# A change to a kernel

A Trainium2 kernel in Tile for eight cores. Each change is traced through the code before it is run; then its result is given, and at the end why.

## The inputs

From the reference program:

~~~python
kernel_name = 'mk_adaln_d1_jaxref_r8_ed7e6e'
~~~

The reference program's inputs, by name, type and shape, before any split over the cores:

~~~text
L0_attn_x: bfloat16 [16, 512, 128]
L0_attn_norm_g: bfloat16 [128]
L0_attn_norm_b: bfloat16 [128]
L0_attn_f_Win: bfloat16 [512, 128]
L0_attn_f_convw: bfloat16 [256, 1, 4]
L0_attn_f_convb: bfloat16 [256]
L0_attn_f_Wx: bfloat16 [40, 256]
L0_attn_f_Wdt: bfloat16 [256, 8]
L0_attn_f_bdt: bfloat16 [256]
L0_attn_f_Alog: bfloat16 [256, 16]
L0_attn_f_D: bfloat16 [256]
L0_attn_f_Wout: bfloat16 [128, 256]
L0_attn_b_Win: bfloat16 [512, 128]
L0_attn_b_convw: bfloat16 [256, 1, 4]
L0_attn_b_convb: bfloat16 [256]
L0_attn_b_Wx: bfloat16 [40, 256]
L0_attn_b_Wdt: bfloat16 [256, 8]
L0_attn_b_bdt: bfloat16 [256]
L0_attn_b_Alog: bfloat16 [256, 16]
L0_attn_b_D: bfloat16 [256]
L0_attn_b_Wout: bfloat16 [128, 256]
L0_ffn_gate_w: bfloat16 [128, 8]
L0_ffn_ew1: bfloat16 [8, 128, 256]
L0_ffn_ew2: bfloat16 [8, 128, 256]
L0_ffn_ew3: bfloat16 [8, 256, 128]
L0_ffn_sw1: bfloat16 [128, 256]
L0_ffn_sw2: bfloat16 [128, 256]
L0_ffn_sw3: bfloat16 [256, 128]
L0_c: bfloat16 [16, 128]
L0_wmod: bfloat16 [128, 768]
~~~

## The kernel

This version passes the check below.

~~~python
import concourse.bass as bass
import concourse.tile as tile
from concourse import mybir
F32 = mybir.dt.float32
BF = mybir.dt.bfloat16
ALU = mybir.AluOpType
ACT = mybir.ActivationFunctionType
ET = mybir.EngineType
PSUM = bass.MemoryType.PSUM
SH = ("core_a", "core_b", "hbm")
DIRS = ("f", "b")
LA = 12
NH = 3
def input_shard_spec():
    return {"L0_attn_x": (SH, None, None), "L0_c": (SH, None)}
def kernel(tc, ins, outs):
    with (
        tc.tile_pool(name="cst", bufs=1) as cst,
        tc.tile_pool(name="wk", bufs=2) as wk,
        tc.tile_pool(name="pb", bufs=3, space=PSUM) as pbp,
        tc.tile_pool(name="py", bufs=2, space=PSUM) as pyp,
        tc.tile_pool(name="pa", bufs=1, space=PSUM) as pap,
        tc.tile_pool(name="pm", bufs=2, space=PSUM) as pmp,
        tc.tile_pool(name="dr", bufs=1, space=bass.MemoryType.DRAM) as drp,
        tc.manual_schedule(engines={ET.Activation, ET.DVE, ET.Pool, ET.PE}),
    ):
        body(tc, ins, outs, cst, wk, pbp, pyp, pap, pmp, drp)
def body(tc, ins, outs, cst, wk, pbp, pyp, pap, pmp, drp):
    nc = tc.nc
    out = outs[0]
    nd = ins["L0_attn_x"]
    V, S, P, PE = nc.vector, nc.scalar, nc.gpsimd, nc.tensor
    def pm(dtype=F32, n=512):
        return pmp.tile([128, n], dtype, name="pm", tag="pm")
    def pb_(dtype=F32, n=512):
        return pbp.tile([128, n], dtype, name="pb", tag="pb")
    xs = [cst.tile([128, 4, 128], BF, name=f"xs{b}") for b in range(2)]
    def load_x(eng, b):
        eng.dma_start(xs[b][:].rearrange("p (c j) d -> p c j d", c=2), nd[b].rearrange("(c p j) d -> p c j d", c=2, p=128))
    cT = cst.tile([128, 2], BF, name="cT")
    nc.sync.dma_start(cT[:], ins["L0_c"][:, :].rearrange("b k -> k b"))
    load_x(nc.sync, 0)
    wmod = cst.tile([128, 768], BF, name="wmod")
    S.dma_start(wmod[:], ins["L0_wmod"][:, :])
    W = {}
    def load_w(eng, z):
        p = f"L0_attn_{z}_"
        w = W[z] = {}
        w["Win"] = cst.tile([128, 4, 128], BF, name=f"Win{z}")
        eng.dma_start(w["Win"][:], ins[p + "Win"][:, :].rearrange("(c e) d -> e c d", e=128))
        sm = w["sm"] = cst.tile([128, 2, 23], BF, name=f"sm{z}")
        eng.dma_start(sm[:, :, 0:4], ins[p + "convw"][:, :, :].rearrange("(h p) o j -> p h (o j)", p=128))
        eng.dma_start(sm[:, :, 4:5], ins[p + "convb"][:].rearrange("(h p o) -> p h o", p=128, o=1))
        w["Wx"] = cst.tile([40, 256], BF, name=f"Wx{z}")
        eng.dma_start(w["Wx"][:], ins[p + "Wx"][:, :])
        w["Wdt"] = cst.tile([128, 2, 8], BF, name=f"Wdt{z}")
        eng.dma_start(w["Wdt"][:], ins[p + "Wdt"][:, :].rearrange("(h p) r -> p h r", p=128))
        eng.dma_start(sm[:, :, 5:6], ins[p + "bdt"][:].rearrange("(h p o) -> p h o", p=128, o=1))
        eng.dma_start(sm[:, :, 6:7], ins[p + "D"][:].rearrange("(h p o) -> p h o", p=128, o=1))
        eng.dma_start(sm[:, :, 7:23], ins[p + "Alog"][:, :].rearrange("(h p) n -> p h n", p=128))
    ngb = cst.tile([128, 2], BF, name="ngb")
    load_w(nc.sync, "f")
    P.dma_start(ngb[:, 0:1], ins["L0_attn_norm_g"][:].rearrange("(p o) -> p o", o=1))
    P.dma_start(ngb[:, 1:2], ins["L0_attn_norm_b"][:].rearrange("(p o) -> p o", o=1))
    load_w(nc.sync, "b")
    load_x(nc.sync, 1)
    ones = cst.tile([128, 4], BF, name="ones")
    V.memset(ones[:], 1.0)
    one32 = cst.tile([128, 1], F32, name="one32")
    V.memset(one32[:], 1.0)
    idb = cst.tile([128, 128], BF, name="idb")
    idf = cst.tile([128, 128], F32, name="idf")
    def diag(o, i, n):
        P.affine_select(
            out=o, in_=i.unsqueeze(2).to_broadcast([128, n, 128]), pattern=[[0, n], [-1, 128]],
            base=0, channel_multiplier=1, compare_op=ALU.is_equal, fill=0.0)
    diag(idb[:].unsqueeze(1), ones[:, 0:1], 1)
    mhalf = cst.tile([128, 8], F32, name="mhalf")
    V.memset(mhalf[:], -0.5)
    ngf = cst.tile([128, 2], F32, name="ngf")
    xnT = [cst.tile([128, 518], BF, name=f"xnT{b}") for b in range(2)]
    for b in range(2):
        P.memset(xnT[b][:, 0:3], 0.0)
        P.memset(xnT[b][:, 515:518], 0.0)
    one_r = cst.tile([1, 128], BF, name="one_r")
    V.memset(one_r[:], 1.0)
    inc_r = cst.tile([1, 384], BF, name="inc_r")
    V.memset(inc_r[:], 0.0)
    V.memset(inc_r[:, 128:256], 1.0)
    sc = cst.tile([128, 2], F32, name="sc")
    S.activation(sc[:], mhalf[:, 0:2], ACT.Silu)
    S.activation(sc[:], cT[:], ACT.Silu)
    s2 = cst.tile([128, 2, 2], BF, name="s2")
    scb = [cst.tile([128, 2, 128], BF, name=f"scb{b}") for b in range(2)]
    mod = cst.tile([128, 2, 768], F32, name="mod")
    def mod_s():
        V.tensor_copy(s2[:, 0], sc[:])
        V.tensor_tensor(out=s2[:, 1], in0=sc[:], in1=s2[:, 0], op=ALU.subtract)
        for b in range(2):
            V.tensor_copy(scb[b][:], s2[:, :, b].unsqueeze(2).to_broadcast([128, 2, 128]))
    def mod_mm(b, q, pool=pm):
        ps = pool()
        PE.matmul(ps[:, 0:384], lhsT=one_r[:], rhs=inc_r[:], start=True, stop=False)
        for i in range(2):
            PE.matmul(ps[:, 0:384], lhsT=scb[b][:, i, :], rhs=wmod[:, q * 384:(q + 1) * 384], start=False, stop=(i == 1))
        S.activation(mod[:, b, q * 384:(q + 1) * 384], ps[:, 0:384], ACT.Copy)
    def M(b, i):
        return mod[:, b, i * 128:(i + 1) * 128]
    def bc4(b, i):
        return M(b, i).unsqueeze(1).to_broadcast([128, 4, 128])
    def gates():
        g = mod[:].rearrange("p b (i d) -> p b i d", i=6)[:, :, 2::3, :]
        sg = wk.tile([128, 2, 2, 128], F32, name="sg", tag="h2", bufs=1)
        ng = wk.tile([128, 2, 2, 128], F32, name="ng", tag="o1", bufs=1)
        V.tensor_scalar(out=sg[:], in0=g, scalar1=0.0, scalar2=2.0, op0=ALU.is_ge, op1=ALU.mult)
        V.tensor_scalar(out=ng[:], in0=g, scalar1=-1.0, scalar2=0.25, op0=ALU.mult, op1=ALU.max)
        V.tensor_tensor(out=ng[:], in0=ng[:], in1=g, op=ALU.max)
        V.scalar_tensor_tensor(out=g, in0=sg[:], scalar=-1.0, in1=ng[:], op0=ALU.add, op1=ALU.mult)
    def stats(src):
        st = wk.tile([128, 4, 6], F32, name="st")
        mv = wk.tile([128, 4, 2], F32, name="mv")
        rs = wk.tile([128, 4], F32, name="rs")
        for j in range(4):
            V.bn_stats(out=st[:, j, :], in_=src[:, j, :])
        for j in range(4):
            V.bn_aggr(out=mv[:, j, :], in_=st[:, j, :])
        V.tensor_scalar_add(rs[:], mv[:, :, 1], 1e-5)
        P.tensor_tensor(out=rs[:], in0=rs[:], in1=mhalf[:, 0:4], op=ALU.pow)
        return mv, rs
    def apply(dst, src, b, isc, ish, mv, rs):
        for j in range(4):
            V.scalar_tensor_tensor(out=dst[:, j, :], in0=src[:, j, :], scalar=mv[:, j, 0:1], in1=M(b, isc), op0=ALU.subtract, op1=ALU.mult)
        for j in range(4):
            V.scalar_tensor_tensor(out=dst[:, j, :], in0=dst[:, j, :], scalar=rs[:, j:j + 1], in1=M(b, ish), op0=ALU.mult, op1=ALU.add)
    xg = [cst.tile([128, 4, 128], F32, name=f"xg{b}") for b in range(2)]
    hs = {}
    sts = {}
    def norm1s(b):
        sts[b] = stats(xs[b])
    def norm1a(b):
        h = hs[b] = wk.tile([128, 4, 128], F32, name="h")
        apply(h, xs[b], b, 1, 0, *sts[b])
        sts[b] = stats(h)
    def norm2a(b):
        h = hs[b]
        xh = wk.tile([128, 4, 128], BF, name="xh", bufs=1)
        mv, rs = sts[b]
        for j in range(4):
            V.tensor_scalar(out=xh[:, j, :], in0=h[:, j, :], scalar1=mv[:, j, 0:1], scalar2=rs[:, j:j + 1], op0=ALU.subtract, op1=ALU.mult)
        sts[b, 0] = xh
    def norm2t(b):
        ps = sts[b, 1] = pm(BF)
        for j in range(4):
            PE.transpose(ps[:, j * 128:(j + 1) * 128], sts[b, 0][:, j, :], idb[:])
    def norm2b(b):
        S.activation(
            xnT[b][:, 3:515].rearrange("d (c p j) -> d c j p", c=2, j=2),
            sts[b, 1][:].rearrange("d (c j p) -> d c j p", c=2, j=2), ACT.Identity, scale=ngf[:, 0:1], bias=ngf[:, 1:2])
    def norm_x(b):
        V.tensor_tensor(out=xg[b][:], in0=hs[b][:], in1=bc4(b, 2), op=ALU.mult)
        V.tensor_tensor(out=xg[b][:], in0=xg[b][:], in1=xs[b][:], op=ALU.add)
    def prep_s(z):
        smf = W[z]["smf"] = cst.tile([128, 2, 23], F32, name=f"smf{z}")
        V.tensor_copy(smf[:, :, 0:5], W[z]["sm"][:, :, 0:5])
    def prep_s2(z):
        V.tensor_copy(W[z]["smf"][:, :, 5:23], W[z]["sm"][:, :, 5:23])
    def prep_d(z):
        w = W[z]
        for hf in range(2):
            dw = w["dw", hf] = wk.tile([128, 4, 128], BF, name="dw")
            diag(dw[:], w["smf"][:, hf, 0:4], 4)
    def prep_w(z):
        w = W[z]
        WT = w["WT"] = cst.tile([128, 2, 4, 128], BF, name=f"WT{z}")
        for hf in range(2):
            ps = pb_()
            for j in range(4):
                PE.matmul(ps[:, j * 128:(j + 1) * 128], lhsT=w["Win"][:, hf, :], rhs=w["dw", hf][:, j, :], start=True, stop=True)
            S.activation(WT[:, hf], ps[:].rearrange("p (j e) -> p j e", j=4), ACT.Copy)
    def prep_x(z):
        w = W[z]
        ps = pm(BF)
        for hf in range(2):
            PE.transpose(ps[:, hf * 40:(hf + 1) * 40], w["Wx"][:, hf * 128:(hf + 1) * 128], idb[0:40, 0:40])
        for hf in range(2):
            PE.transpose(ps[0:8, 128 + hf * 128:256 + hf * 128], w["Wdt"][:, hf, :], idb[:])
        WxT = w["WxT"] = cst.tile([128, 2, 40], BF, name=f"WxT{z}")
        WdT = w["WdT"] = cst.tile([8, 256], BF, name=f"WdT{z}")
        S.activation(WxT[:].rearrange("p h r -> p (h r)"), ps[:, 0:80], ACT.Copy)
        S.activation(WdT[:], ps[0:8, 128:384], ACT.Copy)
        ps = pm(BF)
        for hf in range(2):
            PE.transpose(ps[:, hf * 128:(hf + 1) * 128], w["Win"][:, 2 + hf, :], idb[:])
        WzT = w["WzT"] = cst.tile([128, 256], BF, name=f"WzT{z}")
        S.activation(WzT[:], ps[:, 0:256], ACT.Copy)
    def prep_D(z):
        dD = W[z]["dD"] = cst.tile([128, 2, 128], BF, name=f"dD{z}")
        diag(dD[:], W[z]["smf"][:, :, 6], 2)
    def prep_wout(z):
        w = W[z]
        Wout = cst.tile([128, 256], BF, name=f"Wout{z}")
        nc.sync.dma_start(Wout[:], ins[f"L0_attn_{z}_Wout"][:, :])
        ps = pm(BF)
        for hf in range(2):
            PE.transpose(ps[:, hf * 128:(hf + 1) * 128], Wout[:, hf * 128:(hf + 1) * 128], idb[:])
        WoT = cst.tile([128, 256], BF, name=f"WoT{z}")
        S.activation(WoT[:], ps[:, 0:256], ACT.Copy)
        w["WoG"] = [cst.tile([128, 2, 128], BF, name=f"WoG{z}{b}") for b in range(2)]
        for b in range(2):
            P.tensor_tensor(out=w["WoG"][b][:], in0=WoT[:].rearrange("p (h d) -> p h d", h=2),
                            in1=M(b, 2).unsqueeze(1).to_broadcast([128, 2, 128]), op=ALU.mult)
    u = [[cst.tile([128, 2, 512], BF, name=f"u{b}{zi}") for zi in range(2)] for b in range(2)]
    zs = [[cst.tile([128, 2, 512], BF, name=f"zs{b}{zi}") for zi in range(2)] for b in range(2)]
    def in_u(b, zi, hf, pool=pm):
        w = W[DIRS[zi]]
        ps = pool()
        for j in range(4):
            s = j if zi == 0 else 6 - j
            PE.matmul(ps[:], lhsT=w["WT"][:, hf, j, :], rhs=xnT[b][:, s:s + 512], start=(j == 0), stop=(j == 3))
        S.activation(u[b][zi][:, hf], ps[:], ACT.Silu, bias=w["smf"][:, hf, 4:5])
    def in_z(b, zi, hf, pool=pm):
        w = W[DIRS[zi]]
        ps = pool()
        PE.matmul(ps[:], lhsT=w["WzT"][:, hf * 128:(hf + 1) * 128], rhs=xnT[b][:, 3:515], start=True, stop=True)
        S.activation(zs[b][zi][:, hf], ps[:], ACT.Silu)
    dts = {}
    Bg = {}
    Cg = {}
    Cbt = {}
    xds = {}
    A = [cst.tile([128, 2, 16], F32, name=f"A{zi}") for zi in range(2)]
    cdr = drp.tile([2, 2, 16, 512], BF, name="cdr")
    def xproj(b, zi):
        w = W[DIRS[zi]]
        uu = u[b][zi]
        ps = pm()
        for hf in range(2):
            PE.matmul(ps[0:40, :], lhsT=w["WxT"][:, hf, :], rhs=uu[:, hf, :], start=(hf == 0), stop=(hf == 1))
        xds[b, zi, 1] = ps
        ps = xds[b, zi, 2] = pm()
        for tt in range(4):
            for hf in range(2):
                PE.matmul(ps[:, tt * 32:(tt + 1) * 32], lhsT=uu[:, hf, tt * 128:(tt + 1) * 128],
                          rhs=w["WxT"][:, hf, 8:40], start=(hf == 0), stop=(hf == 1))
    def xproj_e(b, zi):
        xd = xds[b, zi] = wk.tile([40, 512], BF, name="xd")
        V.tensor_copy(xd[:], xds[b, zi, 1][0:40, :])
        nc.sync.dma_start(cdr[zi, b], xd[24:40, :])
        ps = xds[b, zi, 2]
        pv = ps[:, 0:128].rearrange("p (t n) -> p t n", t=4)
        bg = Bg[b, zi] = wk.tile([128, 4, 4, 4], BF, name="Bg")
        V.tensor_copy(bg[:].rearrange("p g t n -> p t g n"), pv[:, :, 0:16].rearrange("p t (g n) -> p t g n", g=4))
        cg = Cg[b, zi] = wk.tile([128, 4, 4], BF, name="Cg")
        V.tensor_copy(cg[:], pv[:, :, 16::4])
    def load_C(b, zi, g):
        Cb = Cbt[b, zi, g] = cst.tile([128, 3, 512], BF, name="Cb", tag="Cb", bufs=5)
        nc.sync.dma_start(Cb[:], cdr[zi, b, 4 * g + 1:4 * g + 4].unsqueeze(0).to_broadcast([128, 3, 512]))
    def dtproj(b, zi, hf):
        w = W[DIRS[zi]]
        if hf == 0:
            dts[b, zi] = cst.tile([128, 2, 512], F32, name="dt", tag="dt", bufs=3)
        ps = pm()
        PE.matmul(ps[:], lhsT=w["WdT"][:, hf * 128:(hf + 1) * 128], rhs=xds[b, zi][0:8, :], start=True, stop=True)
        S.activation(dts[b, zi][:, hf], ps[:], ACT.Softplus, bias=w["smf"][:, hf, 5:6])
    dgt = {}
    dgc = {}
    duT = {}
    pys = {}
    a_t = {}
    b_t = {}
    hh_t = {}
    units = [(0, 0, 0), (0, 0, 1), (0, 1, 0), (0, 1, 1), (1, 0, 0), (1, 0, 1), (1, 1, 0), (1, 1, 1)]
    zdr = drp.tile([5, 128, 128, 16], BF, name="zdr")
    def zero_diag():
        zt = cst.tile([128, 128, 16], BF, name="dgt", tag="dgt", bufs=6)
        V.memset(zt[:], 0.0)
        for g in range(5):
            nc.sync.dma_start(zdr[g], zt[:])
    def diag_bc(b, zi, g):
        t = cst.tile([128, 128, 16], BF, name="dgt", tag="dgt", bufs=6)
        src = (Bg[b, zi][:, g] if g < 4 else Cg[b, zi][:]).rearrange("p t n -> p (t n)")
        if (b, zi) == (0, 0):
            tv = t[:].rearrange("p e r -> p (e r)").rearrange("p (r e) -> p r e", r=16)
            diag(tv, src, 16)
            dgt[b, zi, g] = lambda tt, q, tv=tv: tv[:, tt * 4 + q, :]
        else:
            dgt[b, zi, g] = lambda tt, q, t=t: t[:, :, tt * 4 + q]
            base = zdr[g]
            dd = bass.AP(tensor=base.tensor, offset=base.offset, ap=[[129 * 16, 128], [1, 16]])
            nc.sync.dma_start(dd, src)
            nc.sync.dma_start(t[:], zdr[g])
    def prep_unit(ui):
        b, zi, hf = units[ui]
        du = duT[ui, 0] = wk.tile([128, 512], BF, name="du", bufs=1)
        V.tensor_tensor(out=du[:], in0=dts[b, zi][:, hf], in1=u[b][zi][:, hf], op=ALU.mult)
    def prep_unit_t(ui):
        du = duT[ui, 0]
        ps = pm(BF)
        for tt in range(4):
            PE.transpose(ps[:, tt * 128:(tt + 1) * 128], du[:, tt * 128:(tt + 1) * 128], idb[:])
        duT[ui] = wk.tile([128, 512], BF, name="duT")
        S.activation(duT[ui][:], ps[:], ACT.Copy)
    def emit_a(k):
        ui, n = divmod(k, 16)
        b, zi, hf = units[ui]
        a_t[k] = cst.tile([128, 512], BF, name="a", tag="a", bufs=14)
        S.activation(a_t[k][:], dts[b, zi][:, hf], ACT.Exp, scale=A[zi][:, hf, n:n + 1])
    def loc(k):
        ui, n = divmod(k, 16)
        return (ui, n, *units[ui], *divmod(n, 4))
    def pb_mm(k):
        ui, n, b, zi, hf, g, q = loc(k)
        pb = b_t[k] = pb_()
        for tt in range(4):
            PE.matmul(pb[:, tt * 128:(tt + 1) * 128], lhsT=duT[ui][:, tt * 128:(tt + 1) * 128], rhs=dgt[b, zi, g](tt, q), start=True, stop=True)
    def scan(k):
        ui, n, b, zi, hf, g, q = loc(k)
        if q == 0:
            hh_t[ui, g, 0] = wk.tile([128, 512], BF, name="hq")
            dst = hh_t[ui, g, 0][:]
        else:
            if q == 1:
                hh_t[ui, g] = wk.tile([128, 3, 512], BF, name="hh", bufs=NH)
            dst = hh_t[ui, g][:, q - 1, :]
        a, pb = a_t[k], b_t[k]
        if zi == 0:
            V.tensor_tensor_scan(out=dst, data0=a[:], data1=pb[:], initial=0.0, op0=ALU.mult, op1=ALU.add)
        else:
            V.tensor_tensor_scan(out=dst[:, ::-1], data0=a[:, ::-1], data1=pb[:, ::-1], initial=0.0, op0=ALU.mult, op1=ALU.add)
    def c_trans(k):
        ui, n, b, zi, hf, g, q = loc(k)
        if n == 0:
            pys[ui] = pyp.tile([128, 512], F32, name="py")
            PE.matmul(pys[ui][:], lhsT=W[DIRS[zi]]["dD"][:, hf, :], rhs=u[b][zi][:, hf], start=True, stop=False, skip_group_check=True)
        ps = pm(BF)
        for tt in range(4):
            PE.transpose(ps[:, tt * 128:(tt + 1) * 128], hh_t[ui, g, 0][:, tt * 128:(tt + 1) * 128], idb[:])
        hqT = hh_t[ui, g, 1] = wk.tile([128, 512], BF, name="hqT")
        S.activation(hqT[:], ps[:], ACT.Copy)
    def c_mm(k):
        ui, n, b, zi, hf, g, q = loc(k)
        hqT = hh_t[ui, g, 1]
        for tt in range(4):
            PE.matmul(pys[ui][:, tt * 128:(tt + 1) * 128], lhsT=hqT[:, tt * 128:(tt + 1) * 128], rhs=dgt[b, zi, 4](tt, g), start=False, stop=False, skip_group_check=True)
    def h_c(k):
        ui, n, b, zi, hf, g, q = loc(k)
        hc = hh_t[ui, g, 2] = wk.tile([128, 3, 512], BF, name="hc")
        eng = V if k == 127 else P
        eng.tensor_tensor(out=hc[:], in0=hh_t[ui, g][:], in1=Cbt[b, zi, g][:], op=ALU.mult)
    def n_sum(k):
        ui, n, b, zi, hf, g, q = loc(k)
        for i in range(3):
            PE.matmul(pys[ui][:], lhsT=idb[:], rhs=hh_t[ui, g, 2][:, i, :], start=False, stop=(g == 3 and i == 2), skip_group_check=True)
    def fin_unit(ui):
        b, zi, hf = units[ui]
        V.tensor_tensor(out=zs[b][zi][:, hf], in0=zs[b][zi][:, hf], in1=pys[ui][:], op=ALU.mult)
    x1 = [cst.tile([128, 4, 128], F32, name=f"x1{b}") for b in range(2)]
    acc_bf = [cst.tile([128, 4, 128], BF, name=f"acc{b}") for b in range(2)]
    hT = cst.tile([128, 512], BF, name="hT")
    lT = cst.tile([128, 512], BF, name="lT")
    wg = cst.tile([128, 4, 8], F32, name="wg")
    xsT = cst.tile([128, 8, 512], BF, name="xsT")
    gw = cst.tile([128, 8], BF, name="gw")
    w1 = cst.tile([128, 9, 256], BF, name="w1")
    w2 = cst.tile([128, 9, 256], BF, name="w2")
    w3 = cst.tile([128, 9, 2, 128], BF, name="w3")
    h2s = {}
    ex = {}
    def load_moe():
        e = nc.sync
        e.dma_start(gw[:], ins["L0_ffn_gate_w"][:, :])
        e.dma_start(w1[:, 8, :], ins["L0_ffn_sw1"][:, :])
        e.dma_start(w2[:, 8, :], ins["L0_ffn_sw2"][:, :])
        e.dma_start(w3[:, 8, :, :], ins["L0_ffn_sw3"][:, :].rearrange("(k h) d -> h k d", h=128))
        e.dma_start(w1[:, 0:8, :], ins["L0_ffn_ew1"][:, :, :].rearrange("e d h -> d e h"))
        e.dma_start(w2[:, 0:8, :], ins["L0_ffn_ew2"][:, :, :].rearrange("e d h -> d e h"))
        for kk in range(2):
            e.dma_start(w3[:, 0:8, kk, :], ins["L0_ffn_ew3"][:, kk * 128:(kk + 1) * 128, :].rearrange("e h d -> h e d"))
    def outproj(b):
        ps = pm()
        for j in range(4):
            c, jj = divmod(j, 2)
            for zi, z in enumerate(DIRS):
                for hf in range(2):
                    PE.matmul(ps[:, j * 128:(j + 1) * 128], lhsT=zs[b][zi][:, hf, c * 256 + jj:(c + 1) * 256:2], rhs=W[z]["WoG"][b][:, hf, :],
                              start=(zi == 0 and hf == 0), stop=(zi == 1 and hf == 1))
        sts[b, 3] = ps
    def add_x1(b):
        ps = sts[b, 3]
        V.tensor_tensor(out=x1[b][:], in0=xg[b][:], in1=ps[:].rearrange("p (j d) -> p j d", j=4), op=ALU.add)
    def norm3s(b):
        sts[b] = stats(x1[b])
    def norm3a(b):
        h2 = h2s[b] = wk.tile([128, 4, 128], F32, name="h2", bufs=1)
        apply(h2, x1[b], b, 4, 3, *sts[b])
        h2b = h2s[b, 1] = wk.tile([128, 4, 128], BF, name="h2b", bufs=1)
        P.tensor_copy(h2b[:], h2[:])
    def norm3t(b):
        ps = sts[b, 1] = pm()
        for j in range(4):
            PE.transpose(ps[:, j * 128:(j + 1) * 128], h2s[b][:, j, :], idf[:])
    def norm3b(b):
        S.activation(hT[:], sts[b, 1][:], ACT.Copy)
    def norm3c(b):
        V.tensor_tensor(out=lT[:], in0=sts[b, 1][:], in1=hT[:], op=ALU.subtract)
    def norm3d(b):
        lgp = sts[b, 2] = pm()
        for j in range(4):
            PE.matmul(lgp[:, j * 8:(j + 1) * 8], lhsT=hT[:, j * 128:(j + 1) * 128], rhs=gw[:], start=True, stop=False)
            PE.matmul(lgp[:, j * 8:(j + 1) * 8], lhsT=lT[:, j * 128:(j + 1) * 128], rhs=gw[:], start=False, stop=True)
    def gating_a(b):
        lg = sts["lg"] = wk.tile([128, 4, 8], F32, name="lg", bufs=1)
        V.tensor_copy(lg[:].rearrange("p j e -> p (j e)"), sts[b, 2][:, 0:32])
        mx = sts["mx"] = wk.tile([128, 4, 8], F32, name="mx", bufs=1)
        for j in range(4):
            V.max(out=mx[:, j, :], in_=lg[:, j, :])
        th = sts["th"] = wk.tile([128, 4], F32, name="th", bufs=1)
        V.tensor_tensor(out=th[:], in0=mx[:, :, 0], in1=mx[:, :, 1], op=ALU.subtract)
        S.activation(th[:], th[:], ACT.Tanh, scale=0.5)
    def gating_b(b):
        lg, mx, th = sts["lg"], sts["mx"], sts["th"]
        p2 = wk.tile([128, 4], F32, name="p2", bufs=1)
        m1 = wk.tile([128, 4, 8], F32, name="m1", bufs=1)
        m2 = wk.tile([128, 4, 8], F32, name="m2", bufs=1)
        b8 = lambda t: t.unsqueeze(2).to_broadcast([128, 4, 8])
        V.tensor_tensor(out=m1[:], in0=lg[:], in1=b8(mx[:, :, 0]), op=ALU.is_ge)
        V.tensor_tensor(out=m2[:], in0=lg[:], in1=b8(mx[:, :, 1]), op=ALU.is_ge)
        V.tensor_scalar(out=p2[:], in0=th[:], scalar1=-0.5, scalar2=0.5, op0=ALU.mult, op1=ALU.add)
        V.tensor_tensor(out=m1[:], in0=m1[:], in1=b8(th[:]), op=ALU.mult)
        V.tensor_tensor(out=m2[:], in0=m2[:], in1=b8(p2[:]), op=ALU.mult)
        V.tensor_tensor(out=wg[:], in0=m1[:], in1=m2[:], op=ALU.add)
    def route_d(b, j):
        dg = h2s[b, 2, j] = wk.tile([128, 8, 128], BF, name="dgw")
        diag(dg[:], wg[:, j, :], 8)
    def route(b, j, e4, last):
        dg = h2s[b, 2, j]
        ps = pb_() if last else pm()
        for e in range(4):
            PE.matmul(ps[:, e * 128:(e + 1) * 128], lhsT=h2s[b, 1][:, j, :], rhs=dg[:, e4 * 4 + e, :], start=True, stop=True)
        o, i = xsT[:, e4 * 4:e4 * 4 + 4, j * 128:(j + 1) * 128], ps[:].rearrange("p (e t) -> p e t", e=4)
        if last and e4:
            V.tensor_copy(o, i)
        else:
            S.activation(o, i, ACT.Copy)
    def expert_a(b, ei, hf, last):
        e = (8, 0, 1, 2, 3, 4, 5, 6, 7)[ei]
        if ei == 0 and hf == 0:
            ex["acc"] = pap.tile([128, 512], F32, name="pa")
        gx = hT[:] if e == 8 else xsT[:, e]
        p1 = pb_() if last else pm()
        PE.matmul(p1[:], lhsT=w1[:, e, hf * 128:(hf + 1) * 128], rhs=hT[:], start=True, stop=True)
        p2 = pm()
        PE.matmul(p2[:], lhsT=w2[:, e, hf * 128:(hf + 1) * 128], rhs=gx, start=True, stop=True)
        sl = wk.tile([128, 512], BF, name="sl", bufs=4)
        S.activation(sl[:], p1[:], ACT.Silu)
        x2 = p2
        if not last:
            x2 = wk.tile([128, 512], BF, name="x2", bufs=4)
            S.activation(x2[:], p2[:], ACT.Copy)
        ex[ei, hf] = sl, x2
    def expert_b(b, ei, hf):
        e = (8, 0, 1, 2, 3, 4, 5, 6, 7)[ei]
        sl, x2 = ex[ei, hf]
        pr = wk.tile([128, 512], BF, name="pr", bufs=3)
        V.tensor_tensor(out=pr[:], in0=sl[:], in1=x2[:], op=ALU.mult)
        ex[ei, hf, 1] = pr
    def expert_c(b, ei, hf):
        e = (8, 0, 1, 2, 3, 4, 5, 6, 7)[ei]
        pr = ex[ei, hf, 1]
        for j in range(4):
            PE.matmul(ex["acc"][:, j * 128:(j + 1) * 128], lhsT=pr[:, j * 128:(j + 1) * 128], rhs=w3[:, e, hf, :],
                      start=(ei == 0 and j == 0 and hf == 0), stop=(ei == 8 and hf == 1), skip_group_check=True)
    def finish(b):
        o1 = wk.tile([128, 4, 128], F32, name="o1", bufs=1)
        V.tensor_tensor(out=o1[:], in0=bc4(b, 5), in1=ex["acc"][:].rearrange("p (j d) -> p j d", j=4), op=ALU.mult)
        V.tensor_tensor(out=acc_bf[b][:], in0=o1[:], in1=x1[b][:], op=ALU.add)
    def gather(b):
        every = cst.tile([128, 8, 512], BF, name="every", tag="every", bufs=1)
        with tc.collective(replica_groups=[list(range(8))], shared_outs=[every[:]], sems=1) as cc:
            (recv,) = cc.sems
            cc.remote_dma_broadcast_einops(every[:], acc_bf[b][:].rearrange("p j d -> p (j d)"), remote_sem=recv, repeat="R p f -> S p R f")
            cc.wait_inc(recv, 16, acquire=[every[:]])
        for c in range(2):
            (nc.sync, nc.scalar)[c].dma_start(
                out=out[:, :, :].rearrange("(r b) (c p j) d -> b c p r (j d)", b=2, c=2, p=128)[b, c],
                in_=every[:].rearrange("p r (c f) -> c p r f", c=2)[c])
    norm1s(0)
    mod_s()
    mod_mm(0, 0, pb_)
    prep_s("f")
    prep_d("f")
    prep_x("f")
    norm1a(0)
    prep_w("f")
    V.tensor_copy(ngf[:], ngb[:])
    prep_s2("f")
    norm2a(0)
    norm2t(0)
    norm2b(0)
    prep_s("b")
    prep_s2("b")
    prep_d("b")
    in_u(0, 0, 0, pb_)
    in_u(0, 0, 1, pb_)
    prep_x("b")
    prep_w("b")
    norm1s(1)
    xproj(0, 0)
    xproj_e(0, 0)
    for g in range(4):
        load_C(0, 0, g)
    prep_D("f")
    prep_D("b")
    in_u(0, 1, 0, pb_)
    in_u(0, 1, 1, pb_)
    diag_bc(0, 0, 0)
    diag_bc(0, 0, 1)
    diag_bc(0, 0, 4)
    dtproj(0, 0, 0)
    dtproj(0, 0, 1)
    prep_unit(0)
    xproj(0, 1)
    prep_unit_t(0)
    xproj_e(0, 1)
    dtproj(0, 1, 0)
    dtproj(0, 1, 1)
    for zi, z in enumerate(DIRS):
        S.activation(A[zi][:], W[z]["smf"][:, :, 7:23], ACT.Exp)
        V.tensor_scalar(out=A[zi][:], in0=A[zi][:], scalar1=-1.0, scalar2=None, op0=ALU.mult)
    side = {}
    hold = set()
    def at(k, f, *a):
        side.setdefault(k, []).append(lambda: f(*a))
    at(0, zero_diag)
    at(2, load_moe)
    at(3, diag_bc, 0, 0, 2)
    at(6, mod_mm, 1, 0)
    at(7, diag_bc, 0, 0, 3)
    at(7, mod_mm, 0, 1)
    at(8, mod_mm, 1, 1)
    at(10, norm1a, 1)
    at(12, gates)
    at(15, norm2a, 1)
    at(17, norm2t, 1)
    at(18, norm2b, 1)
    for i, (zi, hf) in enumerate([(0, 0), (0, 1), (1, 0), (1, 1)]):
        at(20 + i // 2, in_z, 0, zi, hf)
        at(22 + i // 2, in_u, 1, zi, hf)
        at(24 + i // 2, in_z, 1, zi, hf)
    hold.update((20, 21, 22, 23, 24, 25))
    at(27, prep_wout, "f")
    at(28, norm_x, 0)
    at(29, prep_wout, "b")
    at(30, norm_x, 1)
    at(31, lambda: diag(idf[:].unsqueeze(1), one32[:, 0:1], 1))
    at(38, xproj, 1, 0)
    at(39, xproj_e, 1, 0)
    at(40, xproj, 1, 1)
    at(41, xproj_e, 1, 1)
    for i, (zi, hf) in enumerate([(0, 0), (0, 1), (1, 0), (1, 1)]):
        at(43 + i // 2, dtproj, 1, zi, hf)
    hold.update((43, 44))
    for ui in range(1, 8):
        b, zi, hf = units[ui]
        at(ui * 16 - 6, prep_unit, ui)
        at(ui * 16 - 4, prep_unit_t, ui)
        at(ui * 16 + 8, fin_unit, ui - 1)
        if hf == 0:
            for g in range(4):
                at(ui * 16 - 12 + 4 * g, load_C, b, zi, g)
                at(ui * 16 - 12 + 4 * g, diag_bc, b, zi, g)
                if g == 0:
                    at(ui * 16 - 11, diag_bc, b, zi, 4)
    at(73, outproj, 0)
    at(74, add_x1, 0)
    at(74, norm3s, 0)
    at(78, norm3a, 0)
    at(81, norm3t, 0)
    at(82, norm3b, 0)
    at(84, norm3c, 0)
    at(85, norm3d, 0)
    at(86, gating_a, 0)
    at(88, gating_b, 0)
    for j in range(4):
        at(88 + 2 * j, route_d, 0, j)
        for e4 in range(2):
            at(91 + 2 * j + e4, route, 0, j, e4, False)
    for i in range(18):
        ei, hf = divmod(i, 2)
        c, r = divmod(i, 6)
        k = (99, 109, 118)[c] + r
        if c < 2:
            hold.add(k)
        at(k, expert_a, 0, ei, hf, False)
        at(k + 3, expert_b, 0, ei, hf)
        at(k + 4, expert_c, 0, ei, hf)
    at(129, finish, 0)
    at(129, gather, 0)
    ka = 0
    while ka < 3:
        emit_a(ka)
        ka += 1
    pb_mm(0)
    pb_mm(1)
    for k in range(133):
        if k not in hold:
            for _ in range(2):
                if ka < min(128, k + LA + 1):
                    emit_a(ka)
                    ka += 1
        if k + 2 < 128:
            pb_mm(k + 2)
        if k < 128:
            scan(k)
            if k % 4 == 3:
                h_c(k)
        if k >= 1 and (k - 1) % 4 == 0 and k - 1 < 128:
            c_trans(k - 1)
        if k >= 4 and (k - 4) % 4 == 0 and k - 4 < 128:
            c_mm(k - 4)
        kk = k - (6 if k < 122 else 5)
        if kk >= 0 and kk % 4 == 3 and kk < 123:
            n_sum(kk)
        for f in side.get(k, ()):
            f()
    n_sum(123)
    n_sum(127)
    fin_unit(7)
    outproj(1)
    add_x1(1)
    norm3s(1)
    norm3a(1)
    norm3t(1)
    norm3b(1)
    norm3c(1)
    norm3d(1)
    gating_a(1)
    gating_b(1)
    for j in range(4):
        route_d(1, j)
        route(1, j, 0, True)
        route(1, j, 1, True)
    for i in range(20):
        if i < 18:
            expert_a(1, i // 2, i % 2, True)
        if 1 <= i < 19:
            expert_b(1, (i - 1) // 2, (i - 1) % 2)
        if i >= 2:
            expert_c(1, (i - 2) // 2, (i - 2) % 2)
    finish(1)
    gather(1)
~~~

## The check

Each version is built for the chip and then run in the instruction-level simulator with its race detector on. The run must end, and the outputs must be finite and agree with the reference within bounds. A version can fail by a data race, a semaphore race, a deadlock, NaN or inf, wrong values, a read of memory that it has not written, or a refusal by the build. The simulator fills memory that was never written with NaN and refuses most reads of bytes that still belong to an earlier tile. Tile gives a tile its slot at its first write; tiles of one tag take their slots in the order in which the code first writes them, while other ready work may be reordered; a deadlock over slots is found when the kernel is built.

## Change 1, to the kernel above

~~~diff
--- before.py
+++ after.py
@@ -43,13 +43,19 @@
     wmod = cst.tile([128, 768], BF, name="wmod")
     S.dma_start(wmod[:], ins["L0_wmod"][:, :])
     W = {}
-    def load_w(eng, z):
+    def load_win(eng, z):
         p = f"L0_attn_{z}_"
         w = W[z] = {}
         w["Win"] = cst.tile([128, 4, 128], BF, name=f"Win{z}")
         eng.dma_start(w["Win"][:], ins[p + "Win"][:, :].rearrange("(c e) d -> e c d", e=128))
         sm = w["sm"] = cst.tile([128, 2, 23], BF, name=f"sm{z}")
         eng.dma_start(sm[:, :, 0:4], ins[p + "convw"][:, :, :].rearrange("(h p) o j -> p h (o j)", p=128))
+    def load_w(eng, z, skip):
+        if not skip:
+            load_win(eng, z)
+        p = f"L0_attn_{z}_"
+        w = W[z]
+        sm = w["sm"]
         eng.dma_start(sm[:, :, 4:5], ins[p + "convb"][:].rearrange("(h p o) -> p h o", p=128, o=1))
         w["Wx"] = cst.tile([40, 256], BF, name=f"Wx{z}")
         eng.dma_start(w["Wx"][:], ins[p + "Wx"][:, :])
@@ -59,10 +65,9 @@
         eng.dma_start(sm[:, :, 6:7], ins[p + "D"][:].rearrange("(h p o) -> p h o", p=128, o=1))
         eng.dma_start(sm[:, :, 7:23], ins[p + "Alog"][:, :].rearrange("(h p) n -> p h n", p=128))
     ngb = cst.tile([128, 2], BF, name="ngb")
-    load_w(nc.sync, "f")
+    load_w(nc.sync, "f", 0)
     P.dma_start(ngb[:, 0:1], ins["L0_attn_norm_g"][:].rearrange("(p o) -> p o", o=1))
     P.dma_start(ngb[:, 1:2], ins["L0_attn_norm_b"][:].rearrange("(p o) -> p o", o=1))
-    load_w(nc.sync, "b")
     load_x(nc.sync, 1)
     ones = cst.tile([128, 4], BF, name="ones")
     V.memset(ones[:], 1.0)
@@ -90,6 +95,8 @@
     sc = cst.tile([128, 2], F32, name="sc")
     S.activation(sc[:], mhalf[:, 0:2], ACT.Silu)
     S.activation(sc[:], cT[:], ACT.Silu)
+    load_win(S, "b")
+    load_w(nc.sync, "b", 1)
     s2 = cst.tile([128, 2, 2], BF, name="s2")
     scb = [cst.tile([128, 2, 128], BF, name=f"scb{b}") for b in range(2)]
     mod = cst.tile([128, 2, 768], F32, name="mod")
@@ -157,8 +164,8 @@
             xnT[b][:, 3:515].rearrange("d (c p j) -> d c j p", c=2, j=2),
             sts[b, 1][:].rearrange("d (c j p) -> d c j p", c=2, j=2), ACT.Identity, scale=ngf[:, 0:1], bias=ngf[:, 1:2])
     def norm_x(b):
-        V.tensor_tensor(out=xg[b][:], in0=hs[b][:], in1=bc4(b, 2), op=ALU.mult)
-        V.tensor_tensor(out=xg[b][:], in0=xg[b][:], in1=xs[b][:], op=ALU.add)
+        P.tensor_tensor(out=xg[b][:], in0=hs[b][:], in1=bc4(b, 2), op=ALU.mult)
+        P.tensor_tensor(out=xg[b][:], in0=xg[b][:], in1=xs[b][:], op=ALU.add)
     def prep_s(z):
         smf = W[z]["smf"] = cst.tile([128, 2, 23], F32, name=f"smf{z}")
         V.tensor_copy(smf[:, :, 0:5], W[z]["sm"][:, :, 0:5])
@@ -292,7 +299,7 @@
     def prep_unit(ui):
         b, zi, hf = units[ui]
         du = duT[ui, 0] = wk.tile([128, 512], BF, name="du", bufs=1)
-        V.tensor_tensor(out=du[:], in0=dts[b, zi][:, hf], in1=u[b][zi][:, hf], op=ALU.mult)
+        (P if ui else V).tensor_tensor(out=du[:], in0=dts[b, zi][:, hf], in1=u[b][zi][:, hf], op=ALU.mult)
     def prep_unit_t(ui):
         du = duT[ui, 0]
         ps = pm(BF)
@@ -429,47 +436,52 @@
         V.tensor_tensor(out=m1[:], in0=m1[:], in1=b8(th[:]), op=ALU.mult)
         V.tensor_tensor(out=m2[:], in0=m2[:], in1=b8(p2[:]), op=ALU.mult)
         V.tensor_tensor(out=wg[:], in0=m1[:], in1=m2[:], op=ALU.add)
-    def route_d(b, j):
+    def route_d(b, j, eng=None):
         dg = h2s[b, 2, j] = wk.tile([128, 8, 128], BF, name="dgw")
-        diag(dg[:], wg[:, j, :], 8)
-    def route(b, j, e4, last):
+        if eng is None:
+            diag(dg[:], wg[:, j, :], 8)
+        else:
+            eng.tensor_tensor(out=dg[:], in0=idb[:].unsqueeze(1).to_broadcast([128, 8, 128]),
+                              in1=wg[:, j, :].unsqueeze(2).to_broadcast([128, 8, 128]), op=ALU.mult)
+    def route(b, j, e4, pool, eng):
         dg = h2s[b, 2, j]
-        ps = pb_() if last else pm()
+        ps = pool()
         for e in range(4):
             PE.matmul(ps[:, e * 128:(e + 1) * 128], lhsT=h2s[b, 1][:, j, :], rhs=dg[:, e4 * 4 + e, :], start=True, stop=True)
         o, i = xsT[:, e4 * 4:e4 * 4 + 4, j * 128:(j + 1) * 128], ps[:].rearrange("p (e t) -> p e t", e=4)
-        if last and e4:
+        if eng is V:
             V.tensor_copy(o, i)
         else:
             S.activation(o, i, ACT.Copy)
-    def expert_a(b, ei, hf, last):
-        e = (8, 0, 1, 2, 3, 4, 5, 6, 7)[ei]
-        if ei == 0 and hf == 0:
+    def ex_1(e, hf, dst, pool):
+        p1 = pool()
+        PE.matmul(p1[:], lhsT=w1[:, e, hf * 128:(hf + 1) * 128], rhs=hT[:], start=True, stop=True)
+        S.activation(dst, p1[:], ACT.Silu)
+    def ex_2(e, hf, dst, pool):
+        p2 = pool()
+        PE.matmul(p2[:], lhsT=w2[:, e, hf * 128:(hf + 1) * 128], rhs=hT[:] if e == 8 else xsT[:, e], start=True, stop=True)
+        if dst is None:
+            return p2[:]
+        S.activation(dst, p2[:], ACT.Copy)
+        return dst
+    def ex_3(e, hf, pr):
+        first, last = (e, hf) == (8, 0), (e, hf) == (7, 1)
+        if first:
             ex["acc"] = pap.tile([128, 512], F32, name="pa")
-        gx = hT[:] if e == 8 else xsT[:, e]
-        p1 = pb_() if last else pm()
-        PE.matmul(p1[:], lhsT=w1[:, e, hf * 128:(hf + 1) * 128], rhs=hT[:], start=True, stop=True)
-        p2 = pm()
-        PE.matmul(p2[:], lhsT=w2[:, e, hf * 128:(hf + 1) * 128], rhs=gx, start=True, stop=True)
-        sl = wk.tile([128, 512], BF, name="sl", bufs=4)
-        S.activation(sl[:], p1[:], ACT.Silu)
-        x2 = p2
-        if not last:
-            x2 = wk.tile([128, 512], BF, name="x2", bufs=4)
-            S.activation(x2[:], p2[:], ACT.Copy)
-        ex[ei, hf] = sl, x2
-    def expert_b(b, ei, hf):
-        e = (8, 0, 1, 2, 3, 4, 5, 6, 7)[ei]
-        sl, x2 = ex[ei, hf]
-        pr = wk.tile([128, 512], BF, name="pr", bufs=3)
-        V.tensor_tensor(out=pr[:], in0=sl[:], in1=x2[:], op=ALU.mult)
-        ex[ei, hf, 1] = pr
-    def expert_c(b, ei, hf):
-        e = (8, 0, 1, 2, 3, 4, 5, 6, 7)[ei]
-        pr = ex[ei, hf, 1]
         for j in range(4):
             PE.matmul(ex["acc"][:, j * 128:(j + 1) * 128], lhsT=pr[:, j * 128:(j + 1) * 128], rhs=w3[:, e, hf, :],
-                      start=(ei == 0 and j == 0 and hf == 0), stop=(ei == 8 and hf == 1), skip_group_check=True)
+                      start=(first and j == 0), stop=last, skip_group_check=True)
+    def moe0_a(e, hf):
+        if hf == 0:
+            ex["sl", e] = wk.tile([128, 2, 512], BF, name="sl", bufs=3)
+            ex["x2", e] = wk.tile([128, 2, 512], BF, name="x2")
+        ex_1(e, hf, ex["sl", e][:, hf], pm)
+        ex_2(e, hf, ex["x2", e][:, hf], pm)
+    def moe0_b(e):
+        P.tensor_tensor(out=ex["sl", e][:], in0=ex["sl", e][:], in1=ex["x2", e][:], op=ALU.mult)
+    def moe0_c(e):
+        for hf in range(2):
+            ex_3(e, hf, ex["sl", e][:, hf])
     def finish(b):
         o1 = wk.tile([128, 4, 128], F32, name="o1", bufs=1)
         V.tensor_tensor(out=o1[:], in0=bc4(b, 5), in1=ex["acc"][:].rearrange("p (j d) -> p j d", j=4), op=ALU.mult)
@@ -484,8 +496,8 @@
             (nc.sync, nc.scalar)[c].dma_start(
                 out=out[:, :, :].rearrange("(r b) (c p j) d -> b c p r (j d)", b=2, c=2, p=128)[b, c],
                 in_=every[:].rearrange("p r (c f) -> c p r f", c=2)[c])
+    mod_s()
     norm1s(0)
-    mod_s()
     mod_mm(0, 0, pb_)
     prep_s("f")
     prep_d("f")
@@ -494,72 +506,85 @@
     prep_w("f")
     V.tensor_copy(ngf[:], ngb[:])
     prep_s2("f")
+    S.activation(A[0][:], W["f"]["smf"][:, :, 7:23], ACT.Exp)
+    S.activation(sc[:], sc[:], ACT.Silu)
     norm2a(0)
     norm2t(0)
     norm2b(0)
+    in_u(0, 0, 0, pb_)
+    in_u(0, 0, 1, pb_)
+    V.tensor_scalar(out=A[0][:], in0=A[0][:], scalar1=-1.0, scalar2=None, op0=ALU.mult)
     prep_s("b")
     prep_s2("b")
+    norm1s(1)
+    prep_D("f")
     prep_d("b")
-    in_u(0, 0, 0, pb_)
-    in_u(0, 0, 1, pb_)
-    prep_x("b")
-    prep_w("b")
-    norm1s(1)
+    mod_mm(1, 0)
+    norm1a(1)
     xproj(0, 0)
     xproj_e(0, 0)
     for g in range(4):
         load_C(0, 0, g)
-    prep_D("f")
-    prep_D("b")
-    in_u(0, 1, 0, pb_)
-    in_u(0, 1, 1, pb_)
+    prep_w("b")
     diag_bc(0, 0, 0)
-    diag_bc(0, 0, 1)
-    diag_bc(0, 0, 4)
+    norm2a(1)
     dtproj(0, 0, 0)
     dtproj(0, 0, 1)
     prep_unit(0)
-    xproj(0, 1)
     prep_unit_t(0)
-    xproj_e(0, 1)
-    dtproj(0, 1, 0)
-    dtproj(0, 1, 1)
-    for zi, z in enumerate(DIRS):
-        S.activation(A[zi][:], W[z]["smf"][:, :, 7:23], ACT.Exp)
-        V.tensor_scalar(out=A[zi][:], in0=A[zi][:], scalar1=-1.0, scalar2=None, op0=ALU.mult)
+    norm2t(1)
+    norm2b(1)
+    diag_bc(0, 0, 4)
+    diag_bc(0, 0, 1)
+    prep_D("b")
     side = {}
     hold = set()
     def at(k, f, *a):
         side.setdefault(k, []).append(lambda: f(*a))
+    def hat(k, f, *a):
+        at(k, f, *a)
+        hold.add(k)
+    def A_b():
+        S.activation(A[1][:], W["b"]["smf"][:, :, 7:23], ACT.Exp)
+    def A_bn():
+        V.tensor_scalar(out=A[1][:], in0=A[1][:], scalar1=-1.0, scalar2=None, op0=ALU.mult)
     at(0, zero_diag)
     at(2, load_moe)
     at(3, diag_bc, 0, 0, 2)
-    at(6, mod_mm, 1, 0)
+    at(5, prep_x, "b")
+    at(6, mod_mm, 0, 1)
     at(7, diag_bc, 0, 0, 3)
-    at(7, mod_mm, 0, 1)
-    at(8, mod_mm, 1, 1)
-    at(10, norm1a, 1)
-    at(12, gates)
-    at(15, norm2a, 1)
-    at(17, norm2t, 1)
-    at(18, norm2b, 1)
-    for i, (zi, hf) in enumerate([(0, 0), (0, 1), (1, 0), (1, 1)]):
-        at(20 + i // 2, in_z, 0, zi, hf)
-        at(22 + i // 2, in_u, 1, zi, hf)
-        at(24 + i // 2, in_z, 1, zi, hf)
-    hold.update((20, 21, 22, 23, 24, 25))
+    at(7, mod_mm, 1, 1)
+    at(8, A_b)
+    at(10, A_bn)
+    hat(10, in_u, 0, 1, 0)
+    hat(10, in_u, 0, 1, 1)
+    hat(11, in_z, 0, 0, 0)
+    hat(11, in_z, 0, 0, 1)
+    hat(12, in_u, 1, 0, 0)
+    hat(12, in_u, 1, 0, 1)
+    hat(13, in_u, 1, 1, 0)
+    hat(13, in_u, 1, 1, 1)
+    at(14, xproj, 0, 1)
+    at(15, xproj_e, 0, 1)
+    at(16, xproj, 1, 0)
+    at(17, xproj_e, 1, 0)
+    hat(18, dtproj, 0, 1, 0)
+    hat(18, dtproj, 0, 1, 1)
+    hat(19, dtproj, 1, 0, 0)
+    hat(19, dtproj, 1, 0, 1)
+    at(24, gates)
     at(27, prep_wout, "f")
     at(28, norm_x, 0)
     at(29, prep_wout, "b")
     at(30, norm_x, 1)
     at(31, lambda: diag(idf[:].unsqueeze(1), one32[:, 0:1], 1))
-    at(38, xproj, 1, 0)
-    at(39, xproj_e, 1, 0)
-    at(40, xproj, 1, 1)
-    at(41, xproj_e, 1, 1)
-    for i, (zi, hf) in enumerate([(0, 0), (0, 1), (1, 0), (1, 1)]):
-        at(43 + i // 2, dtproj, 1, zi, hf)
-    hold.update((43, 44))
+    for i, (b, zi, hf) in enumerate([(0, 1, 0), (0, 1, 1), (1, 0, 0), (1, 0, 1), (1, 1, 0), (1, 1, 1)]):
+        hat(36 + i // 2, in_z, b, zi, hf)
+    at(44, xproj, 1, 1)
+    at(45, xproj_e, 1, 1)
+    hat(52, dtproj, 1, 1, 0)
+    hat(52, dtproj, 1, 1, 1)
     for ui in range(1, 8):
         b, zi, hf = units[ui]
         at(ui * 16 - 6, prep_unit, ui)
@@ -584,16 +609,15 @@
     for j in range(4):
         at(88 + 2 * j, route_d, 0, j)
         for e4 in range(2):
-            at(91 + 2 * j + e4, route, 0, j, e4, False)
+            at(91 + 2 * j + e4, route, 0, j, e4, pm, S)
     for i in range(18):
-        ei, hf = divmod(i, 2)
+        e, hf = (8, 0, 1, 2, 3, 4, 5, 6, 7)[i // 2], i % 2
         c, r = divmod(i, 6)
-        k = (99, 109, 118)[c] + r
-        if c < 2:
-            hold.add(k)
-        at(k, expert_a, 0, ei, hf, False)
-        at(k + 3, expert_b, 0, ei, hf)
-        at(k + 4, expert_c, 0, ei, hf)
+        k = (99, 109, 117)[c] + r
+        (hat if c < 2 else at)(k, moe0_a, e, hf)
+        if hf:
+            at(k + 1, moe0_b, e)
+            at(k + 5, moe0_c, e)
     at(129, finish, 0)
     at(129, gather, 0)
     ka = 0
@@ -633,19 +657,54 @@
     norm3t(1)
     norm3b(1)
     norm3c(1)
+    EX = [(e, hf) for e in (8, 0, 1, 2, 3, 4, 5, 6, 7) for hf in range(2)]
+    sl = {}
+    def tail_1(i):
+        if i < 14:
+            sl[i] = cst.tile([128, 512], BF, name="a", tag="a", bufs=14)[:]
+        else:
+            if i % 2 == 0:
+                sl["t"] = wk.tile([128, 2, 512], BF, name="sl", bufs=3)
+            sl[i] = sl["t"][:, i % 2]
+        ex_1(*EX[i], sl[i], pb_)
+    tail_1(0)
+    tail_1(1)
     norm3d(1)
     gating_a(1)
+    p2 = {}
+    p2[0] = ex_2(*EX[0], None, pm)
+    p2[1] = ex_2(*EX[1], None, pm)
+    for i in range(2, 6):
+        tail_1(i)
     gating_b(1)
     for j in range(4):
-        route_d(1, j)
-        route(1, j, 0, True)
-        route(1, j, 1, True)
-    for i in range(20):
+        route_d(1, j, None if j % 2 == 0 else V)
+    def tail_p(i):
+        V.tensor_tensor(out=sl[i], in0=sl[i], in1=p2[i], op=ALU.mult)
+    tail_p(0)
+    tail_p(1)
+    for i in range(6, 10):
+        tail_1(i)
+    ex_3(*EX[0], sl[0])
+    ex_3(*EX[1], sl[1])
+    for j in range(4):
+        route(1, j, 0, pm, S)
+        route(1, j, 1, pm, V)
+    for i in range(10, 14):
+        tail_1(i)
+    def py_():
+        return pyp.tile([128, 512], F32, name="py")
+    for i in range(2, 20):
         if i < 18:
-            expert_a(1, i // 2, i % 2, True)
-        if 1 <= i < 19:
-            expert_b(1, (i - 1) // 2, (i - 1) % 2)
-        if i >= 2:
-            expert_c(1, (i - 2) // 2, (i - 2) % 2)
+            if i + 12 < 18:
+                tail_1(i + 12)
+            if i % 2:
+                p2[i] = ex_2(*EX[i], None, pm)
+            else:
+                p2[i] = ex_2(*EX[i], wk.tile([128, 2, 512], BF, name="x2")[:, 0], py_)
+        if 3 <= i < 19:
+            tail_p(i - 1)
+        if i >= 4:
+            ex_3(*EX[i - 2], sl[i - 2])
     finish(1)
     gather(1)
~~~

### Trace

1. Hunks in order.
 - `load_win`/`load_w(…, skip)`: the Win, sm[0:4] loads for "b" move to the ACT queue after the Silu; the rest stays on sync.
 - `norm_x`, `prep_unit` (ui>0): V to P, on xg, hs, mod, xs, dts, u, du.
 - `route_d`: optional engine. `route`: pool and engine are arguments.
 - `expert_a/b/c` become `ex_1/2/3` and `moe0_a/b/c`; tag "sl" becomes [128,2,512] with bufs=3, "x2" [128,2,512] with bufs=2, "pr" goes.
 - Prologue: `mod_s` first, A[0] early, norm1/2 of b=1 moved ahead of the loop.
 - Side table: new slots for prep_x("b"), in_u, in_z, xproj, dtproj; A_b, A_bn.
 - MoE of b=0: third chunk starts at 117.
 - Tail of b=1: `tail_1`, `tail_p`, `py_`, tags "a", "sl", "pm", "pb", "py", "dgw".

2. Loads. Does anything read W["b"] before `load_win(S, "b")` creates it? The first user is `prep_s("b")`, after `norm2b(0)`. `load_w(nc.sync, "b", 1)` follows and finds `W[z]["sm"]`. The columns 0:4 and 4:23 are all written by the two functions together. Closed.

3. Engine moves. `norm_x` on P reads hs, mod, xs and writes xg, all SBUF tiles. `prep_unit` on P reads dts and u, SBUF, and writes du. `moe0_b` on P reads sl and x2, both SBUF because `moe0_a` passes an SBUF `dst` to `ex_2`. The Trainium skill (PSUM page) bars GpSimd from PSUM; no operand here lies there. The V form of `route_d` takes idb and wg from SBUF by broadcast.

4. Prologue names. `S.activation(sc[:], sc[:], ACT.Silu)` overwrites sc; its readers are the V copy and the V subtract in `mod_s`, emitted earlier, and Tile orders that pair. A[1] is written at 8 and 10; `emit_a` for unit 2 begins at index 32, and ka cannot exceed k+LA+1, so not before k=20. WT of "b" comes from `prep_w("b")`, WzT of "b" from `prep_x` at 5; the first in_u of zi=1 is at 10 and the first in_z at 36. All written first.

5. Slots of "xd", "Bg" and "Cg" (bufs 2). Writes come in order (0,0), (0,1) at 15, (1,0) at 17, (1,1) at 45. The third needs (0,0) released: its dtproj is in the prologue, and its diag_bc calls end at 7. The fourth needs (0,1): dtproj at 18, diag_bc at 20, 24, 28, 32 and 21. "dt" has 3 slots: (1,1) at 52 needs (0,0), whose last exp is index 31. These close by those numbers.

6. `zs` and `gates`. `fin_unit(0)` at 24 needs in_z(0,0,0) at 11. `fin_unit(2)` at 56 needs in_z(0,1,0) at 36. `gates` at 24 changes mod chunks 2 and 5; chunk 2 is read at 27 by prep_wout and 28 by norm_x. Both mod_mm of q=1 are at 6 and 7. Order holds.

7. MoE of b=0. Chunk one: e=8 at 99/100, 0 at 101/102, 1 at 103/104; b at 101, 103, 105; c at 105, 107, 109. The x2 of e=1 at 103 reuses that of e=8, read at 101. Chunk two: e=2,3,4 from 109, c at 115, 117, 119. Chunk three: e=5 at 117 takes the slot of e=2 (c at 115), e=6 at 119 that of e=3 (117), e=7 at 121 that of e=4 (119). The last c is at 127, `finish` at 129. Three sl slots suffice.

8. Tail, "pm" (2 slots). The `norm3t` tile is released by `norm3c`; the `norm3d` tile by the copy in `gating_a`. `p2[0]` and `p2[1]` then hold both slots until `tail_p(0)` and `tail_p(1)` on V. No other pm request lies between in the code; the next is `route(1, 0, 0, pm, S)`. By itself that is satisfiable if V reaches the two `tail_p`.

9. Does V reach them? Before them on V stands the loop

 `for j in range(4): route_d(1, j, None if j % 2 == 0 else V)`

 Each call makes `wk.tile([128, 8, 128], BF, name="dgw")` with no bufs, so the pool's 2 applies. j=0 (P) and j=1 (V) take the two slots. j=2 (P) needs the slot of j=0, whose readers are the matmuls of `route(1, 0, …)`. j=3 (V) needs the slot of j=1, read by the matmuls of `route(1, 1, …)`. All routes now come after all four route_d calls. Earlier, `route_d` and `route` were interleaved per j, and for b=0 they still are: route_d j=2 at 92 is appended after route j=0's second half at 92.

10. Follow the PE order, since `tc.manual_schedule` names Activation, DVE, Pool and PE. After `tail_1(6..9)`, PE has `ex_3(*EX[0], sl[0])`, `ex_3(*EX[1], sl[1])`, then the routes. `ex_3` reads sl[0] as `tail_p(0)` on V leaves it. V holds `route_d(1,1)`, `route_d(1,3)`, `tail_p(0)`, `tail_p(1)`. So: ex_3(0) waits for tail_p(0); tail_p(0) stands behind route_d(1,3); that waits for the dgw slot of j=1; that waits for route(1,1) on PE, which stands behind ex_3(0). A closed cycle.

11. Is there a way out on another path? Suppose PE could bring the routes forward: `route(1,0,0)` needs a pm slot, and both are held until `tail_p` on V, again behind `route_d(1,3)`. Only V letting `tail_p` pass `route_d(1,3)` would break it, which manual scheduling of DVE speaks against; its exact rule is not printed.

12. Remaining tail. Tag "a" has 14 requests, i=0..13, after all scans are emitted; i=14..17 use two sl tiles. `tail_p` has one PSUM operand at most. "py" needs pys[6] and pys[7] released, done by fin_unit. Per-partition space: sl grows 4 to 6 KiB, x2 stays 4 KiB, pr's 3 KiB goes, so the sum shrinks.

13. Weighing. One fault was found, the dgw cycle between DVE and PE, present on every schedule that keeps code order on those engines. A slot deadlock is found at build, ahead of any simulated result. The doubt is how strictly DVE's order is held. The forecast is a deadlock.

Verdict before the run: it deadlocks (chance of passing: 6 in 100).

### Result

The version deadlocked.

~~~text
concourse.bass_interp.DeadlockException: Deadlock detected!
Tile dgw_2867 (needed by I-2868, InstTensorScalarAffineSelect from kernel.py::79) is waiting for a slot of tag 'dgw' (without tag= or offset=, a tile's tag is its name) of pool 'wk' (bufs=2); all of that tag's slots are held by dgw_2863, dgw_2865.
If the tiles on a line above must be live at the same time, raise bufs= for their tag or give some of them another tag.
Core 0, ins I-2870, InstTensorTensor from kernel.py::444 deadlocked waiting for instruction I-2868, InstTensorScalarAffineSelect from kernel.py::79 to start in instruction I-2870
Core 0, ins I-2871, InstTensorTensor from kernel.py::683 deadlocked waiting for instruction I-2870, InstTensorTensor from kernel.py::444 to start in instruction I-2871
Core 0, ins I-2872, InstTensorTensor from kernel.py::683 deadlocked waiting for instruction I-2871, InstTensorTensor from kernel.py::683 to start in instruction I-2872
Core 0, ins I-2890, InstMatmult from kernel.py::472 deadlocked waiting for instruction I-2871, InstTensorTensor from kernel.py::683 to complete in instruction I-2890
Core 0, ins I-2891, InstMatmult from kernel.py::472 deadlocked waiting for instruction I-2871, InstTensorTensor from kernel.py::683 to complete in instruction I-2891
Core 0, ins I-2891, InstMatmult from kernel.py::472 deadlocked waiting for instruction I-2890, InstMatmult from kernel.py::472 to start in instruction I-2891
Core 0, ins I-2892, InstMatmult from kernel.py::472 deadlocked waiting for instruction I-2890, InstMatmult from kernel.py::472 to start in instruction I-2892
Core 0, ins I-2893, InstMatmult from kernel.py::472 deadlocked 
~~~

## Trying a fix

Steps 9 and 10 hold. I-2868 is the `diag` of `route_d(1, 2)`, refused a `dgw` slot by dgw_2863 and dgw_2865, j=0 and 1. I-2870 is `route_d(1, 3)`, I-2871 and I-2872 the `tail_p` calls, I-2890 the first `ex_3`. The message is cut. Later diagonals must follow routes.

~~~diff
--- before.py
+++ after.py
@@ -678,5 +678,5 @@
         tail_1(i)
     gating_b(1)
-    for j in range(4):
+    for j in range(2):
         route_d(1, j, None if j % 2 == 0 else V)
     def tail_p(i):
@@ -691,4 +691,6 @@
         route(1, j, 0, pm, S)
         route(1, j, 1, pm, V)
+        if j < 2:
+            route_d(1, j + 2, None if j % 2 == 0 else V)
     for i in range(10, 14):
         tail_1(i)
~~~

Only j=0 and j=1 are built before `tail_p`, so V can free both `pm` slots and let `ex_3` run. Diagonals 2 and 3 follow the routes that release their slots, with their engines and order kept. No space is added. The tail's a, sl, x2, pm, pb and py requests close in code order. What remains is a race or wrong value elsewhere in the large change, which the build failure would have hidden. Chance of passing: 85 in 100.

The patched version passed the check.

The pass confirms that the ring is gone and that no second fault hid behind it in the check; the patched version was not run on a chip. The patch cures the fault but gives up building diagonals 2 and 3 before the first expert products. "Later diagonals must follow routes" is too strong: with four `dgw` slots no diagonal of the tail would have to wait for a route of the tail, if the space holds, which no run tested.

## Why change 1 failed

The change puts four `dgw` fills before any route, and the tag has two slots. Tiles of one tag are also first written in code order, even when different engines write them. The j=3 diagonal on the Vector queue therefore waits for the j=2 diagonal on Pool to start, before any slot of its own is in question. Without that rule it would still lack a slot, since both are held until routes that stand behind `ex_3(*EX[0], sl[0])` have run. Pool is a link of the ring, between the Vector queue and the tensor queue.

Before the change, each `route_d(1, j)` was followed at once by both of its routes, and the expert work came after all of them. No fill stood ahead of the work that freed its slot.

On a chip. The build stops while the instructions are being ordered, so no program exists and nothing reaches a chip.

The trace in hindsight. Steps 9 and 10 decided it. The ring in step 10 is right except for one link: "that waits for the dgw slot of j=1". The printed wait of I-2870 is for the j=2 write on Pool to start. Step 13's "between DVE and PE" therefore leaves Pool out of the ring. Step 11's doubt about whether `tail_p` may pass `route_d(1,3)` is settled: I-2871 waits for I-2870 to start. The patched version bears out steps 8 and 12: with the ring gone, the tail's other slots and the space fit the build.

To carry over. When a loop that fills and drains a tag of few slots is split into all fills and then all drains, count the fills against `bufs`. Then check whether, on any engine in manual order, a fill that must wait stands ahead of work that the drains need.
